# A change to a kernel

A Trainium2 kernel in Tile. Each change is traced through the code before it is run; then its result is given, and at the end why.

## The inputs

The reference program's inputs, by name, type and shape:

~~~text
x: float32 [4, 512, 512]
ctx_2048: float32 [4, 1024, 512]
mask_BxS2_bk0: bool [4, 1024]
g_xattn: float32 [2]
g_ffn: float32 [2]
L0_ffn_router_w: float32 [8, 512]
L0_ffn_wg: float32 [8, 512, 512]
L0_ffn_wu: float32 [8, 512, 512]
L0_ffn_wd: float32 [8, 512, 512]
L1_xattn_Wq: float32 [512, 512]
L1_xattn_bq: float32 [512]
L1_xattn_Wk: float32 [512, 512]
L1_xattn_bk: float32 [512]
L1_xattn_Wv: float32 [512, 512]
L1_xattn_bv: float32 [512]
L1_xattn_Wo: float32 [512, 512]
L1_xattn_bo: float32 [512]
L1_ffn_w1: float32 [8, 512, 2048]
L1_ffn_b1: float32 [8, 2048]
L1_ffn_w2: float32 [8, 2048, 512]
L1_ffn_b2: float32 [8, 512]
~~~

## The kernel

This version passes the check below. Parts that the changes do not touch are left out, as marked.

~~~python
from contextlib import ExitStack
import concourse.bass as bass
import concourse.tile as tile
from concourse import mybir
from concourse.masks import make_identity
from concourse._compat import with_exitstack
FP = mybir.dt.float32
BF = mybir.dt.bfloat16
F8 = mybir.dt.float8e4
U8 = mybir.dt.uint8
U32 = mybir.dt.uint32
AF = mybir.ActivationFunctionType
ALU = mybir.AluOpType
AX = mybir.AxisListType
PSUM = bass.MemoryType.PSUM
P = 128
MAGIC = 12582912.0
NEG = -1.0e30
LN_EPS = 1e-5
Q_EPS = 1e-5
@with_exitstack
def flamingo_kernel(
# ... lines 23 to 47 left out
):
    nc = tc.nc
    B, S, D = x.shape
    M = mem.shape[1]
    E = wgT.shape[0]
    F = w1.shape[2]
    NT = S // P
    NK = D // P
    NM = M // P
    NF = F // P
    NH = 16
    HD = D // NH
    CAP = S // E
    HALF = 512
    def pool(stack, name, bufs=1, side=None, space=None):
        kw = {"name": name, "bufs": bufs}
        if side is not None:
            kw["side"] = side
        if space is not None:
            kw["space"] = space
        return stack.enter_context(tc.tile_pool(**kw))
    const = pool(ctx, "const")
    xpool = pool(ctx, "xres")
    ident = const.tile([P, P], FP, tag="ident", name="ident")
    make_identity(nc, ident)
    ident_bf = const.tile([P, P], BF, tag="ident_bf", name="ident_bf")
    nc.vector.tensor_copy(ident_bf, ident)
    ones = const.tile([P, P], FP, tag="ones", name="ones")
    nc.gpsimd.memset(ones, 1.0)
    magic = const.tile([P, 1], FP, tag="magic", name="magic")
    nc.gpsimd.memset(magic, MAGIC)
    iota_e = const.tile([P, E], FP, tag="iota_e", name="iota_e")
# ... lines 80 to 82 left out
    for b in range(B):
        xt = xpool.tile([P, NT, D], FP, tag=f"x{b}", name=f"x{b}")
        xs.append(xt)
    gates = const.tile([P, 4], FP, tag="gates", name="gates")
    graw = const.tile([P, 4], FP, tag="graw", name="graw")
# ... lines 88 to 91 left out
    rT = const.tile([P, NK, E], FP, tag="rT", name="rT")
    nc.gpsimd.dma_start(out=rT, in_=routerT.rearrange("(k p) e -> p k e", p=P))
    bq_t = const.tile([P, NK], FP, tag="bq", name="bq_t")
    nc.gpsimd.dma_start(out=bq_t, in_=bq)
    bk_t = const.tile([P, NK], FP, tag="bk", name="bk_t")
    nc.gpsimd.dma_start(out=bk_t, in_=bk)
    bv_t = const.tile([P, NK], FP, tag="bv", name="bv_t")
    nc.gpsimd.dma_start(out=bv_t, in_=bv)
    bo_t = const.tile([P, D], FP, tag="bo", name="bo_t")
    nc.gpsimd.dma_start(out=bo_t, in_=bo.to_broadcast([P, D]))
    b1_t = const.tile([P, E, NF], FP, tag="b1", name="b1_t")
    nc.gpsimd.dma_start(out=b1_t, in_=b1)
    eps_c = const.tile([P, 1], FP, tag="eps_c", name="eps_c")
# ... lines 105 to 107 left out
    def ln_part(b, j, tag):
        if j == 0:
            mv_of[b] = stat.tile([P, NT, 2], FP, tag="mv", name=f"mv_{tag}_{b}", bufs=6)
        bn = stat.tile([P, 6], FP, tag="bn", name=f"bn_{tag}_{b}_{j}")
        nc.vector.bn_stats(bn, xs[b][:, j, :])
        nc.vector.bn_aggr(mv_of[b][:, j, :], bn)
    def tables(var, w, tag):
        lv = stat.tile([P, w], FP, tag=f"lv{w}", name=f"lv_{tag}")
        nc.scalar.activation(lv, var, AF.Ln, bias=eps_c)
        r0 = stat.tile([P, w], FP, tag=f"r0{w}", name=f"r0_{tag}", bufs=4)
        nc.scalar.activation(r0, lv, AF.Exp, scale=-0.5)
        return r0
    def newton(var, r0, w, tag, eng):
        ve = stat.tile([P, w], FP, tag=f"ve{w}", name=f"ve_{tag}")
        eng.tensor_scalar(ve, var, LN_EPS, None, ALU.add)
        q1 = stat.tile([P, w], FP, tag=f"q1{w}", name=f"q1_{tag}")
        q2 = stat.tile([P, w], FP, tag=f"q2{w}", name=f"q2_{tag}")
        rstd = stat.tile([P, w], FP, tag=f"rstd{w}", name=f"rstd_{tag}", bufs=6)
        if w == 1:
            eng.tensor_scalar(q1, r0, r0, ve, ALU.mult, ALU.mult)
        else:
            q0 = stat.tile([P, w], FP, tag=f"q0{w}", name=f"q0_{tag}")
            eng.tensor_tensor(q0, r0, r0, ALU.mult)
            eng.tensor_tensor(q1, q0, ve, ALU.mult)
        eng.tensor_scalar(q2, q1, -0.5, 1.5, ALU.mult, ALU.add)
        eng.tensor_tensor(rstd, q2, r0, ALU.mult)
        return rstd
    def rsqrt(var, w, tag, eng):
        return newton(var, tables(var, w, tag), w, tag, eng)
    def ln_stats(b, tag, eng):
        mv = mv_of.pop(b)
        return mv[:, :, 0], rsqrt(mv[:, :, 1], NT, f"{tag}_{b}", eng)
    def normalise(dst, b, j, mean, rstd):
        nc.vector.tensor_scalar(
            dst, xs[b][:, j, :], mean, rstd, ALU.subtract, ALU.mult
        )
    def evacuate(i, dst, src):
        if i % 2:
            nc.vector.tensor_copy(dst, src)
        else:
            nc.scalar.copy(dst, src)
    ET = mybir.EngineType
    NQ = B * NT
    NS = NQ + E - 1
    RW = 2 * D + 4
    ROOM = NQ * P
# ... lines 154 to 159 left out
    wmean = sortp.tile([P, 3, E], FP, tag="wmean", name="wmean")
    oh_all = sortp.tile([P, NQ, E], BF, tag="oh_all", name="oh_all")
    rank_all = sortp.tile([P, NQ], FP, tag="rank_all", name="rank_all")
    ws_all = sortp.tile([P, 2, NS], FP, tag="ws_all", name="ws_all")
    widx = sortp.tile([P, NS], U32, tag="widx", name="widx")
    ridx = sortp.tile([P, NS], U32, tag="ridx", name="ridx")
    pos = const.tile([P, NQ], U32, tag="pos", name="pos")
    earlier = sortp.tile([P, P], BF, tag="earlier", name="earlier")
# ... lines 168 to 172 left out
    ones_b = sortp.tile([P, P], BF, tag="ones_b", name="ones_b")
    nc.gpsimd.memset(ones_b, 1.0)
    room_e = sortp.tile([P, E], FP, tag="room_e", name="room_e")
    for e in range(E):
        nc.gpsimd.memset(room_e[:, e : e + 1], float(e * ROOM))
    lane = sortp.tile([P, 1], FP, tag="lane", name="lane")
# ... lines 179 to 182 left out
    cnt = sortp.tile([P, E], FP, tag="cnt", name="cnt")
    first = sortp.tile([P, NS], FP, tag="first", name="first")
# ... lines 185 to 188 left out
    first_lane = sortp.tile([P, NS], FP, tag="first_lane", name="first_lane")
# ... lines 190 to 193 left out
    upto = sortp.tile([P, E, E], FP, tag="upto", name="upto")
# ... lines 195 to 197 left out
    eps_t = sortp.tile([P, 1], FP, tag="eps", name="eps_t")
    nc.gpsimd.memset(eps_t, LN_EPS)
    def place_of(n):
        return (n // NT + 1) % B, n % NT
    back_of = {}
    def fetch_row(back, b, j):
        t = ((b - 1) % B) * NT + j
        nc.gpsimd.indirect_dma_start(
            out=back, out_offset=None, in_=y_d[:, :],
            in_offset=bass.IndirectOffsetOnAxis(ap=pos[:, t : t + 1], axis=0),
        )
        back_of[b, j] = back
    def add_row(b, j, eng):
        xt = xs[b][:, j, :]
        eng.tensor_tensor(xt, xt, back_of.pop((b, j)), ALU.add)
    row_stats = {}
    def row_0(j):
        add_row(0, j, nc.vector)
        bn = stat.tile([P, 6], FP, tag="bn", name=f"bn_r_{j}")
        nc.vector.bn_stats(bn, xs[0][:, j, :])
        mv = stat.tile([P, 2], FP, tag="mv1", name=f"mv_r_{j}", bufs=4)
        nc.vector.bn_aggr(mv, bn)
        row_stats[j] = mv, tables(mv[:, 1:2], 1, f"r_{j}")
# ... lines 221 to 225 left out
    w3_all = w3p.tile([P, 4, NK * D], FP, tag="w3", name="w3_all")
    def ln_tile(n, tag):
        b, j = place_of(n)
        bn = sst.tile([P, 6], FP, tag="bn", name=f"bn_{tag}_{n}")
        nc.vector.bn_stats(bn, xs[b][:, j, :])
        mv = sst.tile([P, 2], FP, tag="mv1", name=f"mv_{tag}_{n}")
        nc.vector.bn_aggr(mv, bn)
        ve = sst.tile([P, 1], FP, tag="ve1", name=f"ve_{tag}_{n}")
        nc.vector.tensor_scalar(ve, mv[:, 1:2], LN_EPS, None, ALU.add)
        lv = sst.tile([P, 1], FP, tag="lv1", name=f"lv_{tag}_{n}")
        nc.scalar.activation(lv, mv[:, 1:2], AF.Ln, bias=eps_t)
        r0 = sst.tile([P, 1], FP, tag="r01", name=f"r0_{tag}_{n}")
        nc.scalar.activation(r0, lv, AF.Exp, scale=-0.5)
        q0 = sst.tile([P, 1], FP, tag="q01", name=f"q0_{tag}_{n}")
        nc.vector.tensor_scalar(q0, r0, r0, ve, ALU.mult, ALU.mult)
        q1 = sst.tile([P, 1], FP, tag="q11", name=f"q1_{tag}_{n}")
        nc.vector.tensor_scalar(q1, q0, -0.5, 1.5, ALU.mult, ALU.add)
        rstd = sst.tile([P, 1], FP, tag=f"rs1{tag}", name=f"rstd_{tag}_{n}", bufs=4)
        nc.vector.tensor_scalar(rstd, q1, r0, None, ALU.mult)
        return mv, rstd
    def normalise_tile(dst, n, mv, rstd):
        b, j = place_of(n)
        nc.vector.tensor_scalar(
            dst, xs[b][:, j, :], mv[:, 0:1], rstd, ALU.subtract, ALU.mult
        )
    with ExitStack() as st:
        rawp = pool(st, "raw")
        wk = pool(st, "a_work", bufs=2)
# ... lines 254 to 260 left out
        mem_of, raw_of, asum_of, xn_of, xnT_of, pr_of, prT_of, s_of = (
            {}, {}, {}, {}, {}, {}, {}, {}
        )
        oh_sum = None
        proj = {}
        def load_x(p):
            b = place_of(p * NT)[0]
            nc.sync.dma_start(out=xs[b], in_=x[b].rearrange("(t p) d -> p t d", p=P))
        def load_memT(p):
            b = place_of(p * NT)[0]
            t = (memc if p % 2 else memp).tile(
                [P, NK, M], FP, tag="memT", name=f"memT_{b}", bufs=1
            )
            nc.sync.dma_start(out=t, in_=memT[b].rearrange("(k p) m -> p k m", p=P))
            mk8 = wk.tile([P, M], U8, tag="mk8", name=f"mk8_{b}", bufs=1)
            nc.sync.dma_start(out=mk8, in_=mask[b : b + 1, :].to_broadcast([P, M]))
            mem_of[p] = [t, None, mk8, None, None]
        def load_first():
# ... lines 279 to 282 left out
            mk8 = wk.tile([P, M], U8, tag="mk8", name=f"mk8_{b}", bufs=1)
            nc.scalar.dma_start(out=mk8, in_=mask[b : b + 1, :].to_broadcast([P, M]))
            t = memp.tile([P, NK, M], FP, tag="memT", name=f"memT_{b}", bufs=1)
            m = memp.tile([P, NM, D], FP, tag="mem", name=f"mem_{b}")
# ... lines 287 to 300 left out
        def load_mem(p):
            b = place_of(p * NT)[0]
            t = memp.tile([P, NM, D], FP, tag="mem", name=f"mem_{b}")
            nc.sync.dma_start(out=t, in_=mem[b].rearrange("(c p) d -> p c d", p=P))
            mem_of[p][1] = t
        def set_mask(p):
            mk8 = mem_of[p][2]
            bias = wk.tile([P, M], FP, tag="mbias", name=f"mbias_{p}")
            if p == 0:
                nc.vector.tensor_scalar(bias, mk8, -1.0, -NEG / scale0, ALU.add, ALU.mult)
            else:
                nc.scalar.activation(
                    bias, mk8, AF.Copy, scale=-NEG / scale0, bias=NEG / scale0
                )
            mem_of[p][3] = bias
        def set_valid(p):
            valid = sst.tile([P, 1], FP, tag="valid", name=f"valid_{p}")
            gv = sst.tile([P, 1], FP, tag="gv", name=f"gv_{p}")
            if p == 0:
                nc.vector.tensor_reduce(valid, mem_of[p][2], AX.X, ALU.max)
            else:
                junk = rawp.tile([P, NK * D], BF, tag="junk", name=f"junk_mk_{p}", bufs=1)
                nc.scalar.activation(junk[:, 0:M], mem_of[p][2], AF.Abs, accum_out=valid)
            nc.vector.tensor_scalar(gv, valid, 1.0, gate_x0, ALU.min, ALU.mult)
            mem_of[p][4] = gv
        def weight_load(q, eng=nc.sync):
            if q >= NWT:
                name, w = (("k", WkT), ("v", WvT), ("q", WqT), ("o", WoT))[q - NWT]
# ... lines 329 to 339 left out
        def weight_sum(q):
            asum = sst.tile([P, 1], FP, tag="asum", name=f"asum_{q}")
            junk = rawp.tile([P, NK * D], BF, tag="junk", name=f"junk_{q}", bufs=1)
            nc.scalar.activation(junk, raw_of[q], AF.Abs, accum_out=asum)
            asum_of[q] = asum
        def weight_scale(q):
            e, k = divmod(q, 3)
            tot = ps_1.tile([P, 512], FP, tag="tot", name=f"tot_{q}")
# ... lines 348 to 354 left out
            sw = sst.tile([P, 1], FP, tag="sw", name=f"sw_{q}")
# ... lines 356 to 359 left out
        def weight_store(q):
            e, k = divmod(q, 3)
            t = rawp.tile([P, NK * D], F8, tag="tern", name=f"t_{q}", bufs=3)
            nc.scalar.activation(t, raw_of.pop(q), AF.Copy, bias=-MAGIC, saturate=False)
            nc.scalar.dma_start(
                out=tern_d[bass.ts(e, P), bass.ts(k, NK * D)], in_=t.bitcast(U8)
            )
        def prepare(n):
            mv, rstd = ln_tile(n, "a")
            xn = wk.tile([P, D], FP, tag="xn", name=f"a_xn_{n}")
            normalise_tile(xn, n, mv, rstd)
            xn_of[n] = xn
        def turn_x(n):
            xn = xn_of.pop(n)
            tp = ps_1.tile([P, NK, P], FP, tag="tpx", name=f"a_tp_{n}")
            for k in range(NK):
                nc.tensor.transpose(tp[:, k, :], xn[:, bass.ts(k, P)], ident)
            xnT = wk.tile([P, NK, P], FP, tag="xnT", name=f"a_xnT_{n}")
            nc.scalar.copy(xnT, tp)
            xnT_of[n] = xnT
        def scores(n):
            xnT, memT_t = xnT_of.pop(n), mem_of[n // NT][0]
            s_ps = ps_s.tile([P, M], FP, tag="s", name=f"a_s_{n}")
            for h in range(M // HALF):
                for k in range(NK):
                    nc.tensor.matmul(
                        s_ps[:, bass.ts(h, HALF)], lhsT=xnT[:, k, :],
                        rhs=memT_t[:, k, bass.ts(h, HALF)],
                        start=(k == 0), stop=(k == NK - 1),
                    )
            s_of[n] = s_ps
        def softmax(n):
            bias = mem_of[n // NT][3]
            pr = wk.tile([P, M], FP, tag="pr", name=f"a_pr_{n}")
            mx = sst.tile([P, 1], FP, tag="mx", name=f"a_mx_{n}")
# ... lines 395 to 398 left out
            nmx = sst.tile([P, 1], FP, tag="nmx", name=f"a_nmx_{n}")
            nc.vector.tensor_scalar(nmx, mx, -1.0, None, ALU.mult)
            rs = sst.tile([P, 1], FP, tag="rs", name=f"a_rs_{n}")
            nc.scalar.activation(pr, pr, AF.Exp, bias=nmx, accum_out=rs)
            pr_of[n] = pr, rs
        def turn_p(n):
            pr = pr_of[n][0]
            prT = wk.tile([P, NM, P], FP, tag="prT", name=f"a_prT_{n}")
            for h in range(NM // 4):
                tp = ps_p.tile([P, 4, P], FP, tag="tp", name=f"a_tp2_{n}_{h}")
                for c in range(4):
                    nc.tensor.transpose(tp[:, c, :], pr[:, bass.ts(h * 4 + c, P)], ident)
                nc.scalar.copy(prT[:, bass.ts(h, 4), :], tp)
            prT_of[n] = prT
        def readout(n, between=None):
            prT, mem_t = prT_of.pop(n), mem_of[n // NT][1]
            o_ps = ps_1.tile([P, D], FP, tag="o", name=f"a_o_{n}")
            for c in range(NM):
                nc.tensor.matmul(
                    o_ps, lhsT=prT[:, c, :], rhs=mem_t[:, c, :],
                    start=(c == 0), stop=(c == NM - 1),
                )
                if between is not None:
                    between(c)
            return o_ps
        def finish(n, o_ps):
            b, j = place_of(n)
            rr = sst.tile([P, 1], FP, tag="rr", name=f"a_rr_{n}")
            nc.vector.reciprocal(rr, pr_of.pop(n)[1])
            co = sst.tile([P, 1], FP, tag="co", name=f"a_co_{n}")
            nc.vector.tensor_tensor(co, rr, mem_of[n // NT][4], ALU.mult)
            nc.vector.scalar_tensor_tensor(
                xs[b][:, j, :], o_ps, co, xs[b][:, j, :], ALU.mult, ALU.add
            )
        def early_keys(ps, h, ks=range(NK)):
            for k in ks:
                nc.tensor.matmul(
                    ps[:, bass.ts(h, HALF)], lhsT=proj["k"][:, k, 0:P],
                    rhs=mem_of[B - 1][0][:, k, bass.ts(h, HALF)],
                    start=(k == 0), stop=(k == NK - 1),
                )
        route_of = {}
        def route_1(n):
            mv, rstd = ln_tile(n, "b")
            xn = wk.tile([P, D], FP, tag="bxn", name=f"b_xn_{n}")
            normalise_tile(xn, n, mv, rstd)
            am = sst.tile([P, 1], FP, tag="am", name=f"b_am_{n}")
            nc.vector.tensor_reduce(am, xn, AX.X, ALU.max, apply_absolute_value=True)
            route_of[n] = xn, am
        def route_2(n):
            xn, am = route_of[n]
            tp = ps_1.tile([P, NK, P], FP, tag="tpx", name=f"b_tp_{n}")
            for k in range(NK):
                nc.tensor.transpose(tp[:, k, :], xn[:, bass.ts(k, P)], ident)
            xnT = wk.tile([P, NK, P], FP, tag="bxnT", name=f"b_xnT_{n}", bufs=1)
            nc.scalar.copy(xnT, tp)
            amc = sst.tile([P, 1], FP, tag="amc", name=f"b_amc_{n}")
            nc.vector.tensor_scalar(amc, am, Q_EPS, None, ALU.max)
            ra = sst.tile([P, 1], FP, tag="ra", name=f"b_ra_{n}")
            nc.vector.reciprocal(ra, amc)
            sx = sst.tile([P, 1], FP, tag="sx", name=f"b_sx_{n}")
            nc.vector.tensor_scalar(sx, ra, 127.0, None, ALU.mult)
            row = wk.tile([P, RW], U8, tag="row", name=f"b_row_{n}", bufs=3)
# ... lines 462 to 465 left out
            rx = sst.tile([P, 1], FP, tag="rx", name=f"b_rx_{n}")
# ... lines 467 to 471 left out
        def route_3(n):
            xnT, row = route_of[n]
            lg_ps = ps_1.tile([P, 512], FP, tag="lg", name=f"b_lgp_{n}")
# ... lines 475 to 479 left out
            lg = sst.tile([P, E], FP, tag="lg", name=f"b_lg_{n}")
            nc.vector.tensor_copy(lg, lg_ps[:, 0:E])
            m8 = sst.tile([P, 8], FP, tag="m8", name=f"b_m8_{n}")
            nc.vector.max(m8, lg)
            i8 = sst.tile([P, 8], U32, tag="i8", name=f"b_i8_{n}")
            nc.vector.max_index(i8, m8, lg)
            idx = sst.tile([P, 1], FP, tag="idx", name=f"b_idx_{n}")
            nc.vector.tensor_copy(idx, i8[:, 0:1])
            nc.vector.tensor_scalar(oh_all[:, n, :], iota_e, idx, None, ALU.is_equal)
        def route_4(n):
            nonlocal oh_sum
            oh = oh_all[:, n, :]
            rk_ps = ps_1.tile([P, 512], FP, tag="lg", name=f"b_rkp_{n}")
# ... lines 493 to 504 left out
            else:
                total = sst.tile([P, E], BF, tag="oh_sum", name=f"b_ohsum_{n}")
# ... lines 507 to 511 left out
            mine = sst.tile([P, E], FP, tag="mine", name=f"b_mine_{n}")
            nc.vector.tensor_tensor(mine, rk_ps[:, 0:E], oh, ALU.mult)
            nc.vector.tensor_reduce(rank_all[:, n : n + 1], mine, AX.X, ALU.add)
            place = sst.tile([P, E], FP, tag="place", name=f"b_place_{n}")
            nc.vector.tensor_tensor(place, room_e, oh, ALU.mult)
            plc = sst.tile([P, 1], FP, tag="plc", name=f"b_plc_{n}")
            nc.vector.tensor_reduce(plc, place, AX.X, ALU.add)
            to = sst.tile([P, 1], U32, tag="to", name=f"b_to_{n}")
# ... lines 520 to 525 left out
        NWT = 3 * E
        def some_weights(h):
            q = h - 2
            if 0 <= q < NWT:
                weight_store(q)
            if 4 <= q + 4 < NWT + 4:
                weight_load(q + 4)
            if 0 <= q + 1 < NWT:
                weight_scale(q + 1)
            if 0 <= q + 2 < NWT:
                weight_sum(q + 2)
# ... lines 537 to 586 left out
        def between(c):
            if c == 0:
                route_3(n - 2)
            elif c == 4:
                route_2(n - 1)
                route_4(n - 2)
            elif c == 5:
                route_3(n - 1)
        finish(n, readout(n, between))
        route_1(n)
        k0_ps = ps_s.tile([P, M], FP, tag="s", name="c_k_0")
# ... lines 598 to 604 left out
        kT_all = memp.tile([P, NK, M], FP, tag="mem", name="c_kT")
        v_all = memp.tile([P, NM, D], FP, tag="memT", name="c_v", bufs=1)
        acc_all = memp.tile([P, 4, 2, S], FP, tag="mem", name="c_acc")
# ... lines 608 to 610 left out
    with ExitStack() as st:
        wk = pool(st, "b_work", bufs=2)
# ... lines 613 to 618 left out
        def small(shape, tag, dt=FP):
            return sortp.tile(shape, dt, tag=tag, name=f"b_{tag}")
        def per_tile(v):
            return v.unsqueeze(1).to_broadcast([P, NS, v.shape[-1]])
        def keys_0(o, n, ps, ks=range(NK)):
            for k in ks:
                nc.tensor.matmul(
                    ps, lhsT=wk_t[:, k, bass.ts(o, P)],
                    rhs=memT_of[0][:, k, bass.ts(n, HALF)],
                    start=(k == 0), stop=(k == NK - 1),
                )
            if k == NK - 1:
                nc.scalar.activation(
                    kT_all[:, o, bass.ts(n, HALF)], ps, AF.Identity, bias=bk_t[:, o : o + 1]
                )
        def values_0(c, ps, ks=range(NK)):
            for k in ks:
                nc.tensor.matmul(
                    ps, lhsT=memT_of[0][:, k, bass.ts(c, P)], rhs=wv_t[:, k, :],
                    start=(k == 0), stop=(k == NK - 1),
                )
            if k == NK - 1:
                nc.scalar.copy(v_all[:, c, :], ps)
        def output_bias(ps, k):
            nc.tensor.matmul(
                ps, lhsT=bv_t[:, k : k + 1].to_broadcast([P, P]), rhs=wo_t[:, k, :],
                start=(k == 0), stop=(k == NK - 1),
            )
            if k == NK - 1:
                nc.vector.tensor_tensor(bo_t, bo_t, ps, ALU.add)
        def bank(tag, name):
            return ps_g.tile(
                [P, D], FP, tag=tag, name=f"c_{name}", bufs=2 if tag[0] == "g" else 1
            )
        def some_terms(n):
            if n % NK == 0:
                filled.append(bank("fill", f"fill_{n}"))
            if n < NK:
                values_0(3, filled[-1], range(n, n + 1))
            else:
                output_bias(filled[-1], n - NK)
        filled = []
        wt_of, row_of, xT_of, gu_of, h_of, c_of, hi_of, cg_of, y_of = (
            {}, {}, {}, {}, {}, {}, {}, {}, {}
        )
        def fetch(i):
            row = wk.tile([P, RW], U8, tag="row", name=f"b_row_{i}", bufs=4)
            nc.gpsimd.indirect_dma_start(
                out=row[:, :], out_offset=None, in_=rows_d[:, :],
                in_offset=bass.IndirectOffsetOnAxis(ap=ridx[:, i : i + 1], axis=0),
            )
            row_of[i] = row
        def fetch_w(i):
            wt = wt_p.tile([P, 3 * NK * D], U8, tag="wt", name=f"b_wt_{i}", bufs=6)
            nc.gpsimd.indirect_dma_start(
                out=wt[:, :], out_offset=None, in_=tern_d[:, :],
                in_offset=bass.IndirectOffsetOnAxis(ap=widx[:, i : i + 1], axis=0),
            )
            wt_of[i] = wt.bitcast(F8).rearrange("p (k c f) -> p k c f", k=3, c=NK)
        values_0(0, bank("y", "vp_0"))
        keys_0(1, 0, bank("g0", "k_1a"))
        k_1b = bank("g1", "k_1b")
        keys_0(1, 1, k_1b, range(0, 2))
        n2 = small([P, E], "n2")
        nc.vector.tensor_scalar(n2, cnt, (P - 1.0) / 2, P * MAGIC, ALU.add, ALU.add)
# ... lines 684 to 693 left out
        nc.gpsimd.tensor_tensor(used, used, iota_e, ALU.mult)
        over = small([P, NS, E - 1], "over")
        nc.vector.tensor_tensor(
            over, first.unsqueeze(2).to_broadcast([P, NS, E - 1]),
            per_tile(ends[:, 0 : E - 1]), ALU.is_ge,
        )
        expert = small([P, NS], "expert")
        nc.vector.tensor_reduce(expert, over, AX.X, ALU.add)
        top = small([P, 1], "top")
# ... lines 703 to 705 left out
        fetch_w(0)
        ohs = small([P, NS, E], "ohs")
        nc.vector.tensor_tensor(
            ohs, per_tile(iota_e), expert.unsqueeze(2).to_broadcast([P, NS, E]), ALU.is_equal
        )
        last = small([P, E], "last")
# ... lines 712 to 726 left out
        def turn(src, tag, i, copy):
            tp = ps_1.tile([P, NK, P], BF, tag=f"t{tag[0]}", name=f"b_tp_{tag}_{i}")
            for k in range(NK):
                nc.tensor.transpose(tp[:, k, :], src[:, bass.ts(k, P)], ident_bf)
            dst = wk.tile([P, NK, P], BF, tag=tag, name=f"b_{tag}_{i}")
            copy(dst, tp)
            return dst
        def up(i):
            xT, w = xT_of.pop(i), wt_of[i]
            gu = []
            for m in range(2):
                ps = ps_g.tile([P, D], FP, tag=f"g{m}", name=f"b_g{m}_{i}")
                for k in range(NK):
                    nc.tensor.matmul(
                        ps, lhsT=xT[:, k, :], rhs=w[:, m, k, :],
                        start=(k == 0), stop=(k == NK - 1),
                    )
                gu.append(ps)
            gu_of[i] = gu
        def scales(i):
            c1 = sst.tile([P, 1], FP, tag="c1", name=f"b_c1_{i}", bufs=4)
            nc.gpsimd.tensor_tensor(
                c1, row_of[i][:, 2 * D : RW].bitcast(FP), ws_all[:, 0, i : i + 1], ALU.mult
            )
            c_of[i] = c1
        def square(i):
            r = wk.tile([P, D], FP, tag="r", name=f"b_r_{i}")
            nc.scalar.activation(r, gu_of[i][0], AF.Relu)
            nc.scalar.activation(r, r, AF.Square)
            h_of[i] = r
        def gate(i):
            r = h_of[i]
            h = wk.tile([P, D], FP, tag="h", name=f"b_h_{i}", bufs=3)
            nc.vector.tensor_tensor(h, gu_of.pop(i)[1], r, ALU.mult)
            hm = sst.tile([P, 1], FP, tag="hm", name=f"b_hm_{i}")
            nc.vector.tensor_reduce(hm, h, AX.X, ALU.max, apply_absolute_value=True)
            c1 = c_of.pop(i)
            hc = sst.tile([P, 1], FP, tag="hc", name=f"b_hc_{i}")
            nc.vector.tensor_scalar(hc, hm, c1, Q_EPS, ALU.mult, ALU.max)
            rh = sst.tile([P, 1], FP, tag="rh", name=f"b_rh_{i}")
            nc.vector.reciprocal(rh, hc)
            kh = sst.tile([P, 1], FP, tag="kh", name=f"b_kh_{i}", bufs=4)
            nc.vector.tensor_scalar(kh, rh, 127.0, c1, ALU.mult, ALU.mult)
            cg = sst.tile([P, 1], FP, tag="cg", name=f"b_cg_{i}", bufs=6)
            nc.gpsimd.tensor_tensor(cg, hc, ws_all[:, 1, i : i + 1], ALU.mult)
            h_of[i], cg_of[i] = (h, kh), cg
        def whole_1(i):
            h, kh = h_of[i]
            nc.scalar.activation(h, h, AF.Identity, bias=magic, scale=kh)
        def whole_2(i):
            h, _ = h_of.pop(i)
            hi = wk.tile([P, D], BF, tag="hi", name=f"b_hi_{i}", bufs=3)
            nc.vector.tensor_scalar(hi, h, -MAGIC, 127.0, ALU.add, ALU.min)
            hi_of[i] = hi
        def down(i, hT):
            y_ps = ps_g.tile([P, D], FP, tag="y", name=f"b_y_{i}", bufs=1)
            w = wt_of.pop(i)
            for k in range(NK):
                nc.tensor.matmul(
                    y_ps, lhsT=hT[:, k, :], rhs=w[:, 2, k, :],
                    start=(k == 0), stop=(k == NK - 1),
                )
            y_of[i] = y_ps
        def store_y(i):
            y = wk.tile([P, D], FP, tag="y", name=f"b_ys_{i}", bufs=3)
            nc.scalar.activation(y, y_of.pop(i), AF.Copy, scale=cg_of.pop(i))
            nc.sync.dma_start(out=y_d[bass.ts(i, P), :], in_=y)
        fetch(0)
# ... lines 795 to 814 left out
        for i in range(-1, NS + 4):
            if 3 <= i + 3 < NS:
                fetch(i + 3)
                fetch_w(i + 3)
            hT = None
            if 0 <= i - 3 < NS:
                hT = turn(hi_of.pop(i - 3), "hT", i - 3, nc.vector.tensor_copy)
            if 0 <= i - 4 < NS:
                store_y(i - 4)
            if 0 <= i - 2 < NS:
                whole_1(i - 2)
                whole_2(i - 2)
            if 0 <= i < NS:
                up(i)
                scales(i)
                square(i)
            if i + 1 < NS:
                row = row_of[i + 1][:, 0 : 2 * D].bitcast(BF)
                xT_of[i + 1] = turn(row, "xT", i + 1, nc.scalar.copy)
                if i == -1:
                    keys_0(1, 1, k_1b, range(2, NK))
            if i >= 4 and i % 2 == 0 and (i - 4) // 2 < 2 * NK:
                some_terms((i - 4) // 2)
            if hT is not None:
                down(i - 3, hT)
            if 0 <= i < NS:
                gate(i)
        keys_0(2, 0, bank("g0", "k_2a"))
        keys_0(2, 1, bank("g1", "k_2b"))
        for j in range(NT):
            back = wk.tile([P, D], FP, tag="y" if j < 3 else "h", name=f"b_back_{j}", bufs=3)
            fetch_row(back, 0, j)
        row_0(0)
        row_0(1)
        values_0(1, bank("y", "vp_1"))
        row_0(2)
        row_0(3)
        values_0(2, bank("g0", "vp_2"))
    sort_stack.close()
    with ExitStack() as st:
        big = pool(st, "c_big")
        wk = pool(st, "c_work", bufs=2)
        class Ring:
            def __init__(self, pool_, count):
                self.pool_, self.count, self.given = pool_, count, 0
            def tile(self, shape, dtype, tag, name):
                self.given += 1
                return self.pool_.tile(
                    shape, dtype, tag=f"{tag}{self.given % self.count}", name=name, bufs=1
                )
# ... lines 865 to 867 left out
        EB = 9
        ET = mybir.EngineType
# ... lines 870 to 872 left out
        NG = B * NK
        U = 16
        AHEAD = 21
        LAG = 4
        T0 = NG * U - AHEAD + 1
        R0 = T0 - 15
        ones_bf = big.tile([P, P], BF, tag="ones_bf", name="c_ones_bf")
        nc.gpsimd.memset(ones_bf, 1.0)
        pieces = []
        for i in range(2):
            t = big.tile([P, NT, 4, HD], BF, tag=f"pc{i}", name=f"c_pc_{i}")
            nc.gpsimd.memset(t, 0.0)
            pieces.append(t)
        kT_of = {g: kT_all[:, g % NK, :] for g in range(NG)}
        qT_of, oT_of = {}, {}
        mxn_of, mT_of, e_of, acc_of, ou_of, rec_of = {}, {}, {}, {}, {}, {}
        stats_of, rstd_of, xn_of, xnT_of = {}, {}, {}, {}
        o_bank = ps_o.tile([P, S], FP, tag="o", name="c_o")
        def load_memory(b):
            t = memc.tile([P, NK, M], FP, tag="memT", name=f"c_memT_{b}", bufs=1)
            nc.sync.dma_start(out=t, in_=memT[b].rearrange("(k p) m -> p k m", p=P))
            memT_of[b] = t
        def normalise_q(b, j, mean=None, rstd=None):
            if j == 0:
                xnT_of[b] = [
                    big.tile([P, 2, S], FP, tag="e", name=f"c_xnT_{b}_{i}", bufs=EB)
                    for i in range(2)
                ]
            xn_of[b, j] = wk.tile([P, D], FP, tag="xn", name=f"c_xn_{b}_{j}")
            if mean is None:
                mean, rstd = (v[:, j : j + 1] for v in stats_of[b])
            normalise(xn_of[b, j], b, j, mean, rstd)
        def turn_q(b, j, by_act=1):
            xn = xn_of.pop((b, j))
            tp = ps_s.tile([P, 4, P], FP, tag="s", name=f"c_tpx_{b}_{j}")
            for k in range(NK):
                nc.tensor.transpose(tp[:, k, :], xn[:, bass.ts(k, P)], ident)
            for i in range(2):
                evacuate(i // by_act, xnT_of[b][i][:, :, bass.ts(j, P)], tp[:, 2 * i : 2 * i + 2, :])
        def project_q(b):
            xnT = xnT_of.pop(b)
            for o in range(NK):
                ps = ps_s.tile([P, 512], FP, tag="s", name=f"c_q_{b}_{o}")
# ... lines 916 to 920 left out
                qT = big.tile([P, S], FP, tag="qT", name=f"c_qT_{b}_{o}", bufs=6)
# ... lines 922 to 926 left out
        def part(h):
            return range(NK) if h is None else range(2 * h, 2 * h + 2)
        def project_k(g, n, h=None):
            b, o = divmod(g, NK)
            if h != 1:
                open_of["k", g, n] = ps_s.tile([P, 512], FP, tag="s", name=f"c_k_{g}_{n}")
# ... lines 933 to 945 left out
        def project_v(b, c, h=None):
            if h != 1:
                open_of["v", b, c] = ps_s.tile([P, 512], FP, tag="s", name=f"c_vp_{b}_{c}")
            ps = open_of["v", b, c]
            for k in part(h):
                nc.tensor.matmul(
                    ps, lhsT=memT_of[b][:, k, bass.ts(c, P)], rhs=wv_t[:, k, :],
                    start=(k == 0), stop=(k == NK - 1),
                )
            if h == 0:
                return
            del open_of["v", b, c]
            nc.scalar.copy(v_all[:, c, :], ps)
        def project_out(b):
            for j in range(NT):
                ps = ps_s.tile([P, 512], FP, tag="s", name=f"c_out_{b}_{j}")
# ... lines 962 to 966 left out
                y = wk.tile([P, D], FP, tag="xn", name=f"c_y_{b}_{j}")
# ... lines 968 to 971 left out
        def score_pairs(t):
# ... lines 973 to 978 left out
            if u < NG * U:
# ... lines 980 to 982 left out
                if ks == 0:
                    mxn_of[gs] = stat.tile(
# ... lines 985 to 991 left out
            ):
                if kind == "s":
                    s_of[i] = ps_s.tile([P, HALF], FP, tag="s", name=f"c_s_{u}_{i}")
                else:
                    t_of[i] = ps_t.tile([P, S], FP, tag="s", name=f"c_t_{t}_{i}")
# ... lines 997 to 1013 left out
            for m, i in enumerate(todo_t):
                if m % 2 == 0:
                    e_of[t + m // 2] = e_t = big.tile(
                        [P, 2, S], FP, tag="e", name=f"c_e_{t + m // 2}", bufs=EB
                    )
                nc.scalar.activation(e_t[:, i % 2, :], t_of[i], AF.Exp)
# ... lines 1020 to 1023 left out
        def split_maxima(g):
            mxn, pc = mxn_of.pop(g), pieces[g % 2]
            mm = stat.tile([P, NT, 4], FP, tag="cmm", name=f"c_mm_{g}")
            nc.vector.tensor_reduce(mm, mxn, AX.X, ALU.max)
            nm = stat.tile([P, NT, 4], FP, tag="cnm", name=f"c_nm_{g}")
            nc.gpsimd.tensor_scalar(nm, mm, -1.0, None, ALU.mult)
            for i in range(3):
                nc.gpsimd.tensor_copy(pc[:, :, :, i], nm)
                if i < 2:
                    nc.gpsimd.tensor_tensor(nm, nm, pc[:, :, :, i], ALU.subtract)
        def turn_maxima(g):
            tp = ps_s.tile([P, NT, P], BF, tag="s", name=f"c_mtp_{g}")
            for j in range(NT):
                nc.tensor.transpose(
                    tp[:, j, :], pieces[g % 2][:, j].rearrange("p i d -> p (i d)"), ident_bf
                )
            mT = wk.tile([P, S], BF, tag="mT", name=f"c_mT_{g}")
            nc.scalar.copy(mT, tp.rearrange("p j q -> p (j q)"))
            mT_of[g] = mT
        def weigh(g, c, h):
            b, o = divmod(g, NK)
            hs = bass.ts(h, S // 2)
            for i in range(4):
# ... lines 1047 to 1052 left out
            if c == NM - 1 and h == 1:
                ou_of[g] = wk.tile([P, S], FP, tag="ou", name=f"c_ou_{g}", bufs=1)
                nc.scalar.copy(ou_of[g], o_bank)
        one_chain = [g for g in range(2, NG - 2) if g not in (3, 7)]
        chains = []
        def add_chunks(t):
            g, k = divmod(t, U)
            c, p = divmod(k, 2)
            if c == 0 or (g == NG - 1 and c >= NM - 2):
                return
            if c == 4 and (g not in one_chain or p == 0):
                return
            eng = nc.vector if g == NG - 1 else nc.gpsimd
            h = 1 if g in one_chain else c // 4
            if c == 1 or c == 5 and g not in one_chain:
                turn = chains.count(p) % 2
                chains.append(p)
                acc = acc_all[:, 2 * turn + p]
                acc_of[g, h, p] = acc
                eng.tensor_tensor(acc, e_of[t - 2], e_of[t], ALU.add)
            else:
                acc = acc_of[g, h, p]
                eng.tensor_tensor(acc, acc, e_of[t], ALU.add)
        def sum_chunks(g, h):
            ps = ps_s.tile([P, S], FP, tag="s", name=f"c_sum_{g}_{h}")
            terms = [(acc_of[g, h, 0], acc_of[g, h, 1])]
            if g == NG - 1 and h == 1:
                terms += [
                    (e_of[g * U + 2 * c], e_of[g * U + 2 * c + 1]) for c in (NM - 2, NM - 1)
                ]
            for n, term in enumerate(terms):
                for i in range(4):
# ... lines 1085 to 1088 left out
                    )
            if h == 1 and g == NG - 1:
                return ps
            if h == 0 or g in one_chain:
                rec_of[g] = wk.tile([P, S], FP, tag="rec", name=f"c_rec_{g}", bufs=1)
                nc.scalar.copy(rec_of[g], ps)
            else:
                nc.vector.tensor_tensor(rec_of[g], rec_of[g], ps, ALU.add)
        def divide(g, q):
            rq = rec_of[g][:, bass.ts(q, P)]
            nc.vector.reciprocal(rq, rq)
            if q == NT - 1:
                oT = big.tile([P, S], FP, tag="oT", name=f"c_oT_{g}", bufs=5)
                eng = nc.vector if g == NG - 2 else nc.gpsimd
                eng.tensor_tensor(oT, ou_of.pop(g), rec_of[g], ALU.mult)
                oT_of[g] = oT
        out_of, tp_of = {}, {}
        def reuse_memory():
            t = memc.tile([P, 2, NK, D], FP, tag="memT", name="c_wo_d_w", bufs=1)
            nc.sync.dma_start(out=t[:, 0], in_=WoT.rearrange("(k p) o -> p k o", p=P))
            nc.sync.dma_start(
                out=t[:, 1], in_=w1[0, :, 0:D].rearrange("(k p) f -> p k f", p=P)
            )
            xt = w3p.tile([P, NK, B, S], FP, tag="w3", name="d_xnT")
            return t[:, 0], t[:, 1], xt
        def normal_d_act(b, j):
            xn = wk.tile([P, D], FP, tag="xn", name=f"d_xn_{b}_{j}")
            rstd, nmr = rstd_of[b]
            nc.scalar.activation(
                xn, xs[b][:, j, :], AF.Identity, bias=nmr[:, j : j + 1],
                scale=rstd[:, j : j + 1],
            )
            return xn
        def normal_d(b, j, mean, rstd):
            xn = wk.tile([P, D], FP, tag="xn", name=f"d_xn_{b}_{j}")
            nc.vector.tensor_scalar(
                xn, xs[b][:, j, :], mean, rstd, ALU.subtract, ALU.mult
            )
            return xn
        def turn_d(pool_, tag, b, j, xn, eng):
            tp = pool_.tile([P, NK, P], FP, tag=tag, name=f"d_tp_{b}_{j}")
            for k in range(NK):
                nc.tensor.transpose(tp[:, k, :], xn[:, bass.ts(k, P)], ident)
            if eng is None:
                return tp
            leave_d(tp, b, j, eng)
        def leave_d(tp, b, j, eng):
            dst = d_xnT[:, :, b, bass.ts(j, P)]
            if eng is nc.scalar:
                nc.scalar.copy(dst, tp)
            else:
                nc.vector.tensor_copy(dst, tp)
        def ln_last(j):
            bn = stat.tile([P, 6], FP, tag="bn", name=f"bn_e_{j}")
            nc.vector.bn_stats(bn, xs[B - 1][:, j, :])
            mv = stat.tile([P, 2], FP, tag="mv1", name=f"mv_e_{j}", bufs=4)
            nc.vector.bn_aggr(mv, bn)
            return mv[:, 0:1], rsqrt(mv[:, 1:2], 1, f"e_{j}", nc.vector)
        def out_begin(j):
            ps = ps_s.tile([P, 512], FP, tag="s", name=f"c_out_{B - 1}_{j}")
            for o in range(NK - 1):
                nc.tensor.matmul(
                    ps, lhsT=oT_of[NG - NK + o][:, bass.ts(j, P)], rhs=wo_last[:, o, :],
                    start=(o == 0), stop=False,
                )
            out_of[j] = ps
        def out_end(j):
            nc.tensor.matmul(
                out_of[j], lhsT=oT_of[NG - 1][:, bass.ts(j, P)], rhs=wo_last[:, NK - 1, :],
                start=False, stop=True,
            )
            xt = xs[B - 1][:, j, :]
            nc.vector.scalar_tensor_tensor(
                xt, out_of.pop(j), gate_x1, xt, ALU.mult, ALU.add
            )
        def divide_last(j, ps):
            q = bass.ts(j, P)
            g = NG - 1
            if j == 0:
                oT_of[g] = big.tile([P, S], FP, tag="oT", name=f"c_oT_{g}", bufs=5)
            rq = rec_of[g][:, q]
            nc.vector.tensor_tensor(rq, rq, ps[:, q], ALU.add)
            nc.vector.reciprocal(rq, rq)
            nc.vector.tensor_tensor(oT_of[g][:, q], ou_of[g][:, q], rq, ALU.mult)
        LEAD = AHEAD + 2
        early = {}
        for i, (f, args) in enumerate(
            [(project_v, (0, c)) for c in (5, 6, 7)] + [(project_k, (3, n)) for n in range(2)]
# ... lines 1177 to 1180 left out
        def normal_0(j):
            mv, r0 = row_stats.pop(j)
            normalise_q(0, j, mv[:, 0:1], newton(mv[:, 1:2], r0, 1, f"c_{j}", nc.vector))
        normal_0(0)
        normal_0(1)
        turn_q(0, 0, 2)
        turn_q(0, 1, 2)
        project_v(0, 4)
        normal_0(2)
        normal_0(3)
        turn_q(0, 2, 2)
        turn_q(0, 3)
        for t in range(-LEAD, NG * U + LAG):
            for j in range(NT):
                d = t + LEAD + NT + 1 - j
                if d % (NK * U) == 0 and 1 <= d // (NK * U) < B:
                    b = d // (NK * U)
                    normalise_q(b, j)
                d = t + LEAD + NT - j
                if d % (NK * U) == 0 and 1 <= d // (NK * U) < B:
                    turn_q(d // (NK * U), j)
            if (t + LEAD) % U == 0 and 0 <= t + LEAD < NG * U:
                g = (t + LEAD) // U
                if g >= NK:
# ... lines 1205 to 1215 left out
                if g >= NK:
                    project_k(g, 0)
                    project_k(g, 1)
            d = t - R0
            if 2 <= d < 14:
                leave_d(
                    tp_of.pop(d - 2), *divmod(d - 2, NT), (nc.vector, nc.scalar)[d % 2]
                )
            if 0 <= d < 12:
                b, j = divmod(d, NT)
                xn_of[b, j] = normal_d_act(b, j)
            if t >= -AHEAD and (t < T0 or t % 2 == 0):
                score_pairs(t)
            if t - 1 in stats_at:
                tag, b = stats_at[t - 1]
                stats_of[b] = mean, rstd = ln_stats(b, tag, nc.gpsimd)
                if tag == "d":
                    nmr = stat.tile([P, NT], FP, tag="nmr", name=f"nmr_{b}", bufs=B - 1)
                    nc.gpsimd.tensor_tensor(nmr, mean, rstd, ALU.mult)
                    nc.gpsimd.tensor_scalar(nmr, nmr, -1.0, None, ALU.mult)
                    rstd_of[b] = rstd, nmr
            if t in early:
                f, args, h = early[t]
                f(*args, h)
            for b, w, d in [(1, 4, t + LEAD)] + [(b, 8, t + 84 - b * NK * U) for b in (2, 3)]:
                if 0 <= d < 4 * w and d % w == 0:
                    back = wk.tile([P, D], FP, tag="xn", name=f"b_back_{b}_{d}")
# ... lines 1243 to 1306 left out
    with ExitStack() as st:
        wp = pool(st, "d_w", bufs=8)
        wk = pool(st, "d_work", bufs=2)
# ... lines 1310 to 1312 left out
        NW = 4
        FW = F // NW
# ... lines 1315 to 1318 left out
        for e in range(E):
            w1c, w2c = [], []
            for n in range(NW):
# ... lines 1322 to 1324 left out
                t = wp.tile([P, NK, FW], FP, tag="w", name=f"d_w1_{e}_{n}")
# ... lines 1326 to 1329 left out
            for n in range(NW):
                t = wp.tile([P, NF // NW, D], FP, tag="w", name=f"d_w2_{e}_{n}")
# ... lines 1332 to 1335 left out
            b2_t = wk.tile([P, D], FP, tag="b2", name=f"d_b2_{e}")
            nc.gpsimd.dma_start(out=b2_t, in_=b2[e : e + 1, :].to_broadcast([P, D]))
            hT = wk.tile([P, NF, B * CAP], FP, tag="hT", name=f"d_hT_{e}")
            for f in range(NF):
                ps = ps_h.tile([P, 512], FP, tag="h", name=f"d_h_{e}_{f}")
# ... lines 1341 to 1354 left out
            for half in range(B * CAP // P):
                last = e == E - 1 and half == B * CAP // P - 1
                for o in ((slice(0, D // 2), slice(D // 2, D)) if last else (slice(0, D),)):
                    ps = ps_o.tile([P, D], FP, tag="o", name=f"d_o_{e}_{half}_{o.start}")
# ... lines 1359 to 1382 left out
def kernel(**inputs):
# ... lines 1384 to 1387 left out
    E, _, F = a["L1_ffn_w1"].shape
# ... lines 1389 to 1414 left out
    args = [
        nc.dram_tensor(k, v.shape, mybir.dt.from_np(v.dtype), kind="ExternalInput").ap()
        for k, v in arrays.items()
    ]
    args.append(nc.dram_tensor("out_0", a["x"].shape, FP, kind="ExternalOutput").ap())
# ... lines 1420 to 1424 left out
~~~

## The check

Each version is built for the chip and then run in the instruction-level simulator with its race detector on. The run must end, and the outputs must be finite and agree with the reference within bounds. A version can fail by a data race, a semaphore race, a deadlock, NaN or inf, wrong values, a read of memory that it has not written, or a refusal by the build. The simulator fills memory that was never written with NaN and refuses most reads of bytes that still belong to an earlier tile. Tile gives a tile its slot at its first write; tiles of one tag take their slots in the order in which the code first writes them, while other ready work may be reordered; a deadlock over slots is found when the kernel is built.

## Change 1, to the kernel above

~~~diff
--- before.py
+++ after.py
@@ -653,10 +653,11 @@
         def some_terms(n):
             if n % NK == 0:
                 filled.append(bank("fill", f"fill_{n}"))
-            if n < NK:
-                values_0(3, filled[-1], range(n, n + 1))
+            m, k = divmod(n, NK)
+            if m == 1:
+                output_bias(filled[-1], k)
             else:
-                output_bias(filled[-1], n - NK)
+                values_0(3 + m, filled[-1], range(k, k + 1))
         filled = []
         wt_of, row_of, xT_of, gu_of, h_of, c_of, hi_of, cg_of, y_of = (
             {}, {}, {}, {}, {}, {}, {}, {}, {}
@@ -812,6 +813,7 @@
         posf = small([P, NQ], "posf")
         nc.vector.tensor_reduce(posf, mine, AX.X, ALU.add)
         nc.vector.tensor_tensor(pos, posf, rank_all, ALU.add)
+        terms_at = [0, 1, 2] + [4 + 2 * m for m in range(9)]
         for i in range(-1, NS + 4):
             if 3 <= i + 3 < NS:
                 fetch(i + 3)
@@ -833,23 +835,37 @@
                 xT_of[i + 1] = turn(row, "xT", i + 1, nc.scalar.copy)
                 if i == -1:
                     keys_0(1, 1, k_1b, range(2, NK))
-            if i >= 4 and i % 2 == 0 and (i - 4) // 2 < 2 * NK:
-                some_terms((i - 4) // 2)
+            if i in terms_at:
+                some_terms(terms_at.index(i))
+            if i == NS:
+                k_2a = bank("g0", "k_2a")
+                keys_0(2, 0, k_2a, range(0, 2))
+            if i == NS + 1:
+                keys_0(2, 0, k_2a, range(2, NK))
+            if i == NS + 2:
+                k_2b = bank("g1", "k_2b")
+                keys_0(2, 1, k_2b, range(0, 1))
             if hT is not None:
                 down(i - 3, hT)
             if 0 <= i < NS:
                 gate(i)
-        keys_0(2, 0, bank("g0", "k_2a"))
-        keys_0(2, 1, bank("g1", "k_2b"))
+        keys_0(2, 1, k_2b, range(1, NK))
         for j in range(NT):
-            back = wk.tile([P, D], FP, tag="y" if j < 3 else "h", name=f"b_back_{j}", bufs=3)
-            fetch_row(back, 0, j)
+            fetch_row(acc_all[:, j, 1, :], 0, j)
+        def normal_0(j):
+            mv, r0 = row_stats.pop(j)
+            rstd = newton(mv[:, 1:2], r0, 1, f"c_{j}", nc.vector)
+            normalise(acc_all[:, j, 0, :], 0, j, mv[:, 0:1], rstd)
         row_0(0)
+        values_0(1, bank("y", "vp_1"))
         row_0(1)
-        values_0(1, bank("y", "vp_1"))
+        normal_0(0)
+        values_0(2, bank("g0", "vp_2"))
         row_0(2)
+        normal_0(1)
         row_0(3)
-        values_0(2, bank("g0", "vp_2"))
+        normal_0(2)
+        normal_0(3)
     sort_stack.close()
     with ExitStack() as st:
         big = pool(st, "c_big")
@@ -1062,7 +1078,7 @@
                 return
             if c == 4 and (g not in one_chain or p == 0):
                 return
-            eng = nc.vector if g == NG - 1 else nc.gpsimd
+            eng = nc.vector if t >= T0 else nc.gpsimd
             h = 1 if g in one_chain else c // 4
             if c == 1 or c == 5 and g not in one_chain:
                 turn = chains.count(p) % 2
@@ -1173,23 +1189,18 @@
         LEAD = AHEAD + 2
         early = {}
         for i, (f, args) in enumerate(
-            [(project_v, (0, c)) for c in (5, 6, 7)] + [(project_k, (3, n)) for n in range(2)]
+            [(project_v, (0, c)) for c in (6, 7)] + [(project_k, (3, n)) for n in range(2)]
         ):
             for h in range(2):
                 early[4 * i + 2 * h - AHEAD + 1] = (f, args, h)
         stats_at = {89: ("c", 2), 121: ("d", 0), 153: ("c", 3), 185: ("d", 1), 217: ("d", 2)}
-        def normal_0(j):
-            mv, r0 = row_stats.pop(j)
-            normalise_q(0, j, mv[:, 0:1], newton(mv[:, 1:2], r0, 1, f"c_{j}", nc.vector))
-        normal_0(0)
-        normal_0(1)
-        turn_q(0, 0, 2)
-        turn_q(0, 1, 2)
-        project_v(0, 4)
-        normal_0(2)
-        normal_0(3)
-        turn_q(0, 2, 2)
-        turn_q(0, 3)
+        project_v(0, 5)
+        xnT_of[0] = [
+            big.tile([P, 2, S], FP, tag="e", name=f"c_xnT_0_{i}", bufs=EB) for i in range(2)
+        ]
+        for j in range(NT):
+            xn_of[0, j] = acc_all[:, j, 0, :]
+            turn_q(0, j, 2 if j < NT - 1 else 1)
         for t in range(-LEAD, NG * U + LAG):
             for j in range(NT):
                 d = t + LEAD + NT + 1 - j
~~~

### Trace

1. The hunks, in order.
 - `some_terms`: `m, k = divmod(n, NK)`. m = 1 goes to `output_bias`, any other m to `values_0(3 + m, ...)`. It touches the one "fill" PSUM bank and `v_all`.
 - `terms_at`: a new list of 12 trip numbers.
 - Sort loop: terms run at those trips. `k_2a` (tag g0) and `k_2b` (g1) open at trips NS and NS + 2.
 - After the loop: the gathers go to `acc_all[:, j, 1, :]` and the normalised rows to `acc_all[:, j, 0, :]`. `vp_1` and `vp_2` move. `normal_0` moves here.
 - `add_chunks`: VectorE from t >= T0.
 - `early`: `project_v` now covers (6, 7).
 - Start of the last phase: `project_v(0, 5)`, `xnT_of[0]` made directly, and `xn_of[0, j]` are views of `acc_all`.

2. Sizes. `turn_q` fills a `[P, 4, P]` tile with NK transposes. The `for b in (2, 3)` gathers and `xn_of` over 12 = 3 * NT tiles suit B = 4 and NT = 4. So S = 512. `scores` uses M in halves of 512, and the old chunk list 0, 1, 2, 3, 4, 5, 6, 7 gives NM = 8. A `[P, D]` fp32 bank of 2 KiB gives D = 512 and NK = 4. NG = 16 and U = 16, hence T0 = 256 - 21 + 1 = 236.

3. Does every term run? `[0, 1, 2] + [4 + 2 * m for m in range(9)]` is 0, 1, 2, 4, 6, ..., 20, which is 12 numbers. The loop ends at trip NS + 3, and NS = 16 + E - 1. Even E = 2 gives NS = 17 and a last trip of 20, so all 12 run. n = 0..3 is m = 0, n = 4..7 is m = 1, n = 8..11 is m = 2.

4. What do they compute? For n = 0, `m, k = 0, 0` and `values_0(3, ..., range(0, 1))` starts the group. n = 3 has k = 3, stops it, and copies to `v_all[:, 3, :]`. n = 4 opens a new fill tile. Its first write waits for that copy, which Tile tracks. n = 7 adds the bank into `bo_t`. n = 8 gives `values_0(5, ..., range(0, 1))`, and n = 11 finishes with `nc.scalar.copy(v_all[:, 5, :], ps)`. The start and stop flags go with k = 0 and k = 3 each time, so every group is closed before the next one uses the bank.

5. Which chunks of `v_all` are then written for batch 0?
 - `values_0(0, bank("y", "vp_0"))`: chunk 0.
 - Fill groups: 3 and 5.
 - `values_0(1, ...)` and `values_0(2, ...)`: 1 and 2.
 - `project_v(0, 5)`: chunk 5 again.
 - `early` with `for c in (6, 7)`: 6 and 7.

 The set is {0, 1, 2, 3, 5, 6, 7}. The old code had `project_v(0, 4)` among the removed lines and 5 in the early list. Chunk 4 now has no printed writer, while chunk 5 has two.

6. Could another line fill chunk 4? The other `project_v` calls would lie in left-out parts of the loop. The printed guard `if g >= NK` before `project_k(g, 0)` is for later batches, b = g // NK >= 1. The left-out lines are unchanged, and before the change the printed calls covered each of the 8 chunks exactly once. No printed line writes `v_all[:, 4, :]` for b = 0.

7. Who reads it? `weigh(g, c, h)` runs c up to NM - 1 = 7, as `if c == NM - 1 and h == 1` shows, and accumulates into `o_bank`. Its matmul lines are left out. The weighted sum over the 8 memory chunks needs the values of every c, so group g = 0 reads chunk 4 before any batch-1 projection.

8. What lies in those bytes? `v_all = memp.tile([P, NM, D], FP, tag="memT", bufs=1)` shares one slot with the earlier `memT` of `memp`. `load_memT` uses `memp` for even p, so p = 2 was the last there. Chunk 4 is bytes 8192 to 10239 per partition, and the earlier memory tile wrote them. The new tile took the slot at its first write, chunk 0, and never wrote these. They are neither NaN nor fresh; they belong to an earlier tile, and the simulator refuses such a read.

9. The new use of `acc_all`. `[P, 4, 2, S]` gives each `acc_all[:, j, 1, :]` 512 fp32, equal to D. The whole is 16384 bytes, the same as `kT_all` and `mem`, so the slot does not grow. Is `acc_all[:, j, 0, :]` written before `turn_q` reads it? `normal_0(j)` runs for j = 0..3, each after `row_0(j)` filled `row_stats[j]`. Each gather precedes its `add_row`. `add_chunks` later overwrites these bytes through the same tile, and Tile orders that after the transposes read them.

10. The split key groups. `k_2a` opens at trip NS, when `up` has ended, in a g0 slot of two. `vp_2` takes the next and waits for a `gu` release that `square(NS - 1)` already supplies. `k_2b` starts with k = 0 and is finished by `range(1, NK)` after the loop. The two groups lie in separate banks, so one group's start does not clear the other's written bits, which the Trainium skill's PSUM page gives as the danger within a bank. `vp_1` in "y" follows `store_y(NS - 1)` at trip NS + 3.

11. `add_chunks` on VectorE from t = 236 changes engine in the middle of a chain for g = 14. Both engines touch only SBUF operands, and the tile history puts a wait at the change. `turn_q(0, j, 2 if j < NT - 1 else 1)` matches the old arguments 2, 2, 2, 1. `xnT_of[0]` is made before its first write, as `normalise_q` did for j = 0.

12. Weighing. The gathers into `acc_all`, the split key groups and the engine change all close. The missing values chunk 4 does not, and it is independent of schedule: chunk 5 is computed twice and chunk 4 never for batch 0. The forecast is that the simulator stops at `weigh` of group 0, c = 4, on a read of bytes of `v_all` that still hold the earlier `memT` tile. Wrong values would follow only if that read were allowed.

Verdict before the run: it reads memory that it has not written, or goes out of bounds (chance of passing: 3 in 100).

### Result

The version read memory that it had not written, or went out of bounds.

~~~text
RuntimeError: Attempt to read data for sbuf tensor c_v_2806 (id: 836) accessed memory that's potentially conflicting with
  - memT_3_825 (line 271, id: 241)
~~~

## Trying a fix

Steps 5 and 8 found it. The refused read is of `c_v_2806` (id 836), the `v_all` tile; the bytes belong to `memT_3_825` (id 241, line 271), the p = 2 load of batch 3. The m = 2 group must fill chunk 4, so the index becomes `3 + m // 2`.

~~~diff
--- before.py
+++ after.py
@@ -658,5 +658,5 @@
                 output_bias(filled[-1], k)
             else:
-                values_0(3 + m, filled[-1], range(k, k + 1))
+                values_0(3 + m // 2, filled[-1], range(k, k + 1))
         filled = []
         wt_of, row_of, xT_of, gu_of, h_of, c_of, hi_of, cg_of, y_of = (
~~~

With m = 0 and m = 2 the fill groups write chunks 3 and 4; 0, 1 and 2 come from the sort phase, 5 from `project_v(0, 5)`, 6 and 7 from `early`. Each of the 8 chunks then has one writer. No tile, bank or matmul is added. What remains is a fault that the stopped run hid, in the reuse of `acc_all` or in the engine change of `add_chunks`; steps 9 to 11 hold, so that weighs little. Chance of passing: 88 in 100.

The patched version passed the check.

The pass confirms that one changed index closes the fault; the patched version was not run on a chip. The patch cures it: the third fill group now writes chunk 4, and `project_v(0, 5)` stays the writer of 5. It gives up nothing of the change and adds no order. The code shows another place to mend, the chunk number in `project_v(0, 5)`. No run tested the other hunks alone.

## Why change 1 failed

The rule comes from the message and the check: most reads of bytes that still belong to an earlier tile are refused, and this one was. So every chunk of `v_all` must be written before the first read of that chunk. Before the change, `project_v(0, 4)` gave chunk 4 its writer. The reader is likely a matmul of `weigh` for group 0, whose lines are left out.

On a chip nothing else fills those bytes, so batch 0 would use leftover memory values as V: wrong results (not run).

The trace in hindsight. The forecast was right. Step 5 decided it by listing the writers of each chunk, and step 8 named the leftover `memT` tile of p = 2. One label in step 1 is false, with no bearing on the verdict: the phase that starts with `project_v(0, 5)` is not the last, since the `d_w` phase follows it. Step 6 rests on left-out loop lines for the absence of another writer, and step 7 on the unseen matmuls of `weigh`. The message confirms that `c_v` is read where it was not written, though not the chunk or group. The pass of the patched version, with only the chunk index altered, bears out step 6, and in the simulator also settles the doubts over `acc_all`, the split key groups and the move to VectorE, taken together.

To carry over. When a change moves some pieces of a tile's fill to another place, list every index that is written, compare the list with the indices that are read, and check that each is written before its first read: an index written twice may stand where another is missing, and in a reused slot the gap holds the earlier tile.
